# A change to a kernel

A Trainium2 kernel in raw Bass. Each change is traced through the code before it is run; then its result is given, and at the end why.

## The inputs

From the reference program:

~~~python
kernel_name = 'mk_gnn_ffn_d1_gnn_r32_4f9da9'
~~~

The reference program's inputs, by name, type and shape:

~~~text
x: float32 [3125, 256]
src: int32 [53125]
dst: int32 [53125]
L0_gnn_W_self: float32 [256, 256]
L0_gnn_W_neigh: float32 [256, 256]
L0_gnn_b: float32 [256]
L0_ffn_gate_w: float32 [256, 16]
L0_ffn_gate_b: float32 [16]
L0_ffn_w1: float32 [16, 256, 512]
L0_ffn_b1: float32 [16, 512]
L0_ffn_w2: float32 [16, 512, 256]
L0_ffn_b2: float32 [16, 256]
L0_ffn_gamma: float32 [256]
L0_ffn_beta: float32 [256]
~~~

## The kernel

This version passes the check below. Parts that the changes do not touch are left out, as marked.

~~~python
import concourse.bass as bass
from concourse import mybir
from contextlib import ExitStack
N = 3125
D = 256
E = 53125
NEXP = 16
F = 512
EPS = 1e-5
P = 128
KC = D // P
FC = F // P
BT = 125
NB = N // BT
GB = 5
NG = NB // GB
GT = GB * BT
ET = -(-E // P)
TPR = 8
ER = ET // TPR
ETP = ET + 8
QT = 4
QR = 4
RING = QT * QR
NIT = ET // RING
LAG = 2
AGGW = N + P + 9
FAR = 1.0e6
NWIN = -(-N // P)
WSS = 16.0
WS1 = 16.0
WS2 = 64.0
NITEM = NEXP + (2 * N - NEXP) // P
SKIP = 1 << 20
ARENA = 7680
NTHR = -(-N // P)
FETCH_AHEAD = 6
def build(nc, x, src, dst, w_self, w_neigh, gnn_b, gate_w, gate_b, w1, b1, w2, b2, gamma, beta, out):
    f32, f16, i32, u32 = mybir.dt.float32, mybir.dt.float16, mybir.dt.int32, mybir.dt.uint32
    ALU = mybir.AluOpType
    ACT = mybir.ActivationFunctionType
    AX = mybir.AxisListType
    ctx = ExitStack()
    with ctx:
        def sb(name, shape, dt=f32):
            return ctx.enter_context(nc.sbuf_tensor(name, shape, dt))
        def sem(name):
            return ctx.enter_context(nc.semaphore(name))
        def dram(name, shape, dt=f32):
            return nc.dram_tensor(name, shape, dt, kind="Internal").ap()
        h_tab = dram("h_tab", [N, 2 * D], f16)
# ... lines 52 to 56 left out
        AGG = sb("AGG", [P, KC + 1, AGGW])
        ident = sb("ident", [P, P])
        ident16 = sb("ident16", [P, P], f16)
        iota = sb("iota", [P, P])
        iotap = sb("iotap", [P, 1])
# ... lines 62 to 66 left out
        ws = sb("ws", [P, 2, KC, D], f16)
        wn = sb("wn", [P, KC, D])
        gw = sb("gw", [P, KC, NEXP])
        brow = sb("brow", [1, D])
        gb_b = sb("gb_b", [BT, NEXP])
        beta_b = sb("beta_b", [BT, D])
        b1T = sb("b1T", [P, NEXP * FC])
        need = sb("need", [1, ER + 1])
# ... lines 75 to 82 left out
        irregular = sb("irregular", [1, 1], i32)
        arena = sb("arena", [P, ARENA])
        at = [0]
        def part(words):
            a = at[0]
            at[0] += words
            assert at[0] <= ARENA, at[0]
            return arena[:, a:a + words]
        pro = W2[:, :, :, :, :].rearrange("p e s c f -> p (e s c f)").bitcast(f32)
        X = pro[0:BT, 0:NB * D].rearrange("p (b d) -> p b d", d=D)
        H = pro[0:BT, NB * D:2 * NB * D].rearrange("p (b d) -> p b d", d=D)
        pr1 = W1[:, :, :, :, :].rearrange("p e s c f -> p (e s c f)").bitcast(f32)
        H16 = pr1[0:BT, 0:NB * D].bitcast(f16).rearrange("p (b a d) -> p b a d", a=2, d=D)
        o = NB * D
        L = TPR * P
        srow = pr1[0:ER, o:o + L].bitcast(i32)
        drow = pr1[0:ER, o + L:o + 2 * L].bitcast(i32)
        drow2 = pr1[0:ER, o + 2 * L:o + 3 * L].bitcast(i32)
        srowf = pr1[0:ER, o + 3 * L:o + 4 * L]
        drowf = pr1[0:ER, o + 4 * L:o + 5 * L]
        drowf2 = pr1[0:ER, o + 5 * L:o + 6 * L]
        o += 6 * L
        wsf = pr1[:, o:o + KC * D].rearrange("p (k d) -> p k d", d=D)
        b1rows = pr1[0:NEXP * FC, o + KC * D:o + KC * D + P]
        o += KC * D + P
        stats0 = pr1[0:BT, o:o + NB * 6].rearrange("p (b s) -> p b s", s=6)
        mv0 = pr1[0:BT, o + 200:o + 200 + NB * 2].rearrange("p (b s) -> p b s", s=2)
        rstd0 = pr1[0:BT, o + 260:o + 260 + NB]
        tmp0 = [pr1[0:BT, a:a + NB] for a in (o + 290, o + 320)]
        bmin = pr1[0:ER, o + 350:o + 351]
        bmax = pr1[0:ER, o + 351:o + 352]
        bad = pr1[0:ER, o + 352:o + 353]
        badf = pr1[0:1, o + 353:o + 354]
        lateness = pr1[0:1, o + 354:o + 355]
        late_row = pr1[0:1, o + 360:o + 360 + ER]
        wnf = pr1[:, o + 420:o + 420 + KC * D].rearrange("p (k d) -> p k d", d=D)
        assert o + 420 + KC * D <= NEXP * 2 * KC * F // 2
        msg = part(RING * D).bitcast(f16).rearrange("p (q u a d) -> p q u a d", u=QT, a=2, d=D)
        oh = part(2 * QT * P // 2).bitcast(f16).rearrange("p (h u c) -> p h u c", u=QT, c=P)
        wstg1 = W1[:, NEXP - 1, :, :, :].rearrange("p s c f -> p (s c f)").bitcast(f32)
        wstg2 = W2[:, NEXP - 1, :, :, :].rearrange("p s c f -> p (s c f)").bitcast(f32)
        srcT = part(ET).bitcast(i32)
        relT = part(ETP)
        base_row = part(ER).bitcast(i32)
# ... lines 127 to 139 left out
        BK = NB * 2
        CH = BK // NG
# ... lines 142 to 145 left out
        AFTER_GT = N + 1
        ag = [AFTER_GT]
        def spare(words):
            a = ag[0]
            ag[0] += words
            assert ag[0] <= (KC + 1) * AGGW, ag[0]
            return agg_f[:, a:a + words]
# ... lines 153 to 181 left out
        WPLACE = 2 * KC * F + 4 * FC * D
# ... lines 183 to 195 left out
        Z = [z.rearrange("p (b k d) -> p b k d", k=2, d=D) for z in late[0:NG]]
        late = late[NG:]
        Y = [late[c // 2][:, c % 2 * GB * D:(c % 2 + 1) * GB * D].rearrange("p (b d) -> p b d", d=D) for c in range(NG)]
# ... lines 199 to 207 left out
        PS = ctx.enter_context(nc.psum_tensor("PS", [P, 8, 512], f32))
# ... lines 209 to 221 left out
        p_sum = [PS[0:BT, 3 * s:3 * s + 3, :].rearrange("p n (h d) -> p (n h) d", d=D) for s in range(2)]
        const_loaded = sem("const_loaded")
        consts_made = sem("consts_made")
        edges_loaded = sem("edges_loaded")
        edge_pads = sem("edge_pads")
        x_loaded = [sem(f"x_loaded{c}") for c in range(NG)]
        h_made = sem("h_made")
        h_hi = sem("h_hi")
        h_lo = sem("h_lo")
        h_lo_dve = sem("h_lo_dve")
        flag_ready = sem("flag_ready")
        fb_staged = sem("fb_staged")
        fb_gathered = [sem(f"fb_gathered{u}") for u in range(TPR)]
# ... lines 235 to 238 left out
        h_stored = sem("h_stored")
        dve_step = sem("dve_step")
        waits_passed = sem("waits_passed")
        rows_ready = sem("rows_ready")
        edge_T = sem("edge_T")
        edge_out = sem("edge_out")
# ... lines 245 to 315 left out
        out_last = sem("out_last")
        out_stored = sem("out_stored")
        out_b = out.rearrange("(c b p) d -> c p b d", p=BT, b=GB)
        POOL_LOW = 3
        BANKED = [slice(b, min(b + 2, GB)) for b in range(0, GB, 2)]
        x_b = x.rearrange("(c b p) d -> c p b d", p=BT, b=GB)
        h_b = h_tab.rearrange("(c b p) d -> c p b d", p=BT, b=GB)
        DMA = 16
        def carry(engine):
            engine.sem_inc(waits_passed, 1)
        def counted_link(engine, signal, base):
            n = [0]
            def link(ins, alone=False):
                n[0] += 1
                ins.then_inc(signal, 1)
                engine.wait_ge(signal, base + n[0])
                if alone:
                    carry(engine)
            return link, n
        def rsqrt(v, link, var, tmp, y):
            link(v.tensor_scalar(tmp[0], var, EPS, None, ALU.add))
            link(v.tensor_scalar(tmp[1].bitcast(i32), tmp[0].bitcast(i32), 1, None, ALU.logical_shift_right))
            link(v.tensor_scalar(y.bitcast(i32), tmp[1].bitcast(i32), -1.0, float(0x5F3759DF), ALU.mult, ALU.add))
            for _ in range(3):
                link(v.scalar_tensor_tensor(tmp[1], y, -0.5, y, ALU.mult, ALU.mult))
                link(v.tensor_tensor(tmp[1], tmp[1], tmp[0], ALU.mult))
                link(v.scalar_tensor_tensor(y, tmp[1], 1.5, y, ALU.add, ALU.mult))
        def run_item(job, n, ahead, m):
            k = n + ahead
            if m is not None:
                job(k % 4, m + k // 4)
            elif 0 <= k < NITEM:
                job(k % 4, k // 4)
        block = ctx.enter_context(nc.Block())
        SPANS = [(0, LAG, "both", None), (LAG, LAG + 1, "both", "first"), (LAG + 1, NEXP - 1, "both", "block"),
                 (NEXP - 1, NEXP, "last w1", "block"), (NEXP, NIT - 1, None, "block"), (NIT - 1, NIT, None, "last")]
        LATE = [(1, LAG + 1, "both", False, False), (LAG + 1, LAG + 2, "both", True, False),
                (LAG + 2, NEXP, "both", True, True), (NEXP, NEXP + 1, "last w1", True, True), (NEXP + 1, NIT, None, True, True)]
        @block.sync
        def _(sp):
            full = ER - 1
            rest = E - full * L
            sp.wait_ge(edge_pads, 3)
            for t, a in ((srow, src), (drow, dst), (drow2, dst)):
                sp.dma_start(t[0:full, :], a[0:full * L].rearrange("(r c) -> r c", c=L)).then_inc(edges_loaded, DMA)
                sp.dma_start(t[full:ER, 0:rest], a[full * L:E].rearrange("(r c) -> r c", r=1)).then_inc(edges_loaded, DMA)
            for c in range(NG):
                sp.dma_start(X[:, c * GB:(c + 1) * GB, :], x_b[c]).then_inc(x_loaded[c], DMA)
            for t, a in ((wsf, w_self.rearrange("(k p) d -> p k d", p=P)),
                         (wnf, w_neigh.rearrange("(k p) d -> p k d", p=P)),
                         (gw[:, :, :], gate_w.rearrange("(k p) e -> p k e", p=P)),
                         (brow[:, :], gnn_b.rearrange("(a d) -> a d", a=1)),
                         (gb_b[:, :], gate_b.rearrange("(a d) -> a d", a=1).to_broadcast([BT, NEXP])),
                         (beta_b[:, :], beta.rearrange("(a d) -> a d", a=1).to_broadcast([BT, D])),
                         (b1rows, b1.rearrange("e (c f) -> (e c) f", f=P))):
                sp.dma_start(t, a).then_inc(const_loaded, DMA)
            for c in range(NG):
                if c < POOL_LOW:
                    sp.wait_ge(h_lo, c + 1)
                else:
                    sp.wait_ge(h_lo_dve, c - POOL_LOW + 1)
                sp.dma_start(h_b[c], H16[:, c * GB:(c + 1) * GB, :, :].rearrange("p b a d -> p b (a d)")).then_inc(h_stored, DMA)
            sp.wait_ge(h_stored, NG * DMA)
            sp.wait_ge(edge_out, 6)
            sp.sem_inc(w1_lo, 1)
            sp.sem_inc(w2_lo, 1)
            sp.sem_inc(hT_made, 1)
# ... lines 383 to 385 left out
            def block_load(j):
                sp.wait_ge(hT_made, j + 1)
                sp.dma_start(hx_h[0:BT, :, :], h_tab[bass.ds(j * BT, BT), :].rearrange("p (a d) -> p a d", a=2)).then_inc(hxh_loaded, DMA)
                sp.wait_ge(x1_made, j + 1)
                sp.dma_start(hx_x[0:BT, :], x[bass.ds(j * BT, BT), :]).then_inc(hxx_loaded, DMA)
            def block_store(j):
                sp.wait_ge(x1_ready, j + 1)
                sp.dma_start(xx_tab[bass.ds(j * BT, BT), :].rearrange("p (a d) -> p a d", a=2), xx[0:BT, :, :]).then_inc(xx_stored, DMA)
                sp.wait_ge(xt_lo, j + 1)
                carry(sp)
                sp.dma_start(xh_tab[bass.ds(j * BT, BT), :].rearrange("p (a d) -> p a d", a=2), xh[0:BT, :, :]).then_inc(xh_stored, DMA)
# ... lines 397 to 421 left out
            def xx_load(q):
                sp.dma_start(XX3[q][0:BT, :, :, :],
                             xx_tab[q * GT:(q + 1) * GT, :].rearrange("(b p) (a d) -> p b a d", p=BT, a=2)).then_inc(zx_loaded[q], DMA)
# ... lines 425 to 446 left out
        def _(pool):
            g = nc.gpsimd
            g.iota(iota[:, :], [[1, P]], base=0, channel_multiplier=0, allow_small_or_imprecise_dtypes=True).then_inc(consts_made, 1)
            g.iota(iotap[:, :], [[0, 1]], base=0, channel_multiplier=1, allow_small_or_imprecise_dtypes=True).then_inc(consts_made, 1)
            g.iota(need[0:1, 1:ER + 1], [[BT, NIT], [0, 2]], base=-BT * (LAG - 1), channel_multiplier=0,
                   allow_small_or_imprecise_dtypes=True).then_inc(consts_made, 1)
            g.memset(ident[:, :], 0.0).then_inc(consts_made, 1)
            g.memset(lower[:, :], 0.0).then_inc(consts_made, 1)
            g.memset(bias_one[:, :], WSS).then_inc(consts_made, 1)
            g.memset(ones16[:, :], 1.0).then_inc(consts_made, 1)
            pool.wait_ge(consts_made, 3)
            g.memset(need[0:1, 0:1], 0.0).then_inc(consts_made, 1)
            pool.wait_ge(consts_made, 8)
            g.affine_select(out=ident[:, :], in_=ident[:, :], compare_op=ALU.not_equal, fill=1.0,
                            base=0, pattern=[[-1, P]], channel_multiplier=1).then_inc(consts_made, 1)
            g.affine_select(out=lower[:, :], in_=lower[:, :], compare_op=ALU.is_ge, fill=1.0,
                            base=0, pattern=[[-1, BT]], channel_multiplier=1).then_inc(consts_made, 1)
            g.tensor_copy(iota16[:, :], iota[:, :]).then_inc(consts_made, 1)
            pool.wait_ge(consts_made, 11)
            g.tensor_copy(ident16[:, :], ident[:, :]).then_inc(consts_made, 1)
            g.tensor_copy(lower16[:, :], lower[:, :]).then_inc(consts_made, 1)
            pool.wait_ge(edges_loaded, 6 * DMA)
            g.tensor_copy(srowf, srow).then_inc(rows_ready, 1)
            g.memset(AGG[:, :, :], 0.0).then_inc(consts_made, 1)
            for c in range(POOL_LOW):
                bs = slice(c * GB, (c + 1) * GB)
                pool.wait_ge(h_hi, c + 1)
                g.tensor_tensor(H16[:, bs, 1, :], H[:, bs, :], H16[:, bs, 0, :], ALU.subtract).then_inc(h_lo, 1)
            pool.wait_ge(h_stored, NG * DMA)
            pool.wait_ge(flag_ready, 1)
            flag = pool.value_load(irregular[0:1, 0:1], min_val=0, max_val=1)
            with pool.If(flag == 1):
                with pool.Fori(0, NWIN) as w:
                    with pool.Fori(0, ER) as r:
                        pool.wait_ge(fb_staged, ER * w + r + 1)
                        carry(pool)
                        for j in range(TPR):
# ... lines 484 to 486 left out
            for q in range(NIT * QR):
                s = q % QR
                if q >= QR:
                    pool.wait_ge(quads_done, q + 1)
                for u in range(QT):
                    t = QT * q + u
# ... lines 493 to 510 left out
            def fetch(n):
                pool.wait_ge(x16_copied, n + 1)
                g.indirect_dma_start(xsr[:, n % 4, :].bitcast(f16), None, xh_tab[:, :],
                                     bass.IndirectOffsetOnAxis(ap=tok_of[:, n:n + 1], axis=0)).then_inc(xs_in[n % 4], DMA)
            def send(n):
                pool.wait_ge(yo_ready, n + 3)
                g.indirect_dma_start(z_tab[:, :], bass.IndirectOffsetOnAxis(ap=meta_of[:, n, 0:1].bitcast(i32), axis=0),
                                     yo[:, n % 4, :], None, bounds_check=2 * N - 1, oob_is_err=False).then_inc(yo_out[n % 4], DMA)
# ... lines 519 to 526 left out
            def add_x1(q):
                pool.wait_ge(scaled, q + 1)
                g.tensor_tensor(Y[q][0:BT, :, :], Y[q][0:BT, :, :], XX3[q][0:BT, :, 0, :], ALU.add).then_inc(out_ready, 1)
            def add_z(q):
                pool.wait_ge(zx_loaded[q], 2 * DMA)
                for bs in BANKED:
                    g.tensor_tensor(Z[q][0:BT, bs, 0, :], Z[q][0:BT, bs, 0, :], Z[q][0:BT, bs, 1, :], ALU.add).then_inc(z_added, 1)
            for q in range(NG - 1):
                add_z(q)
# ... lines 536 to 539 left out
        @block.scalar
        def _(act):
            a = nc.scalar
            act.wait_ge(edge_T, 1)
            a.activation(srcT[:, 0:ET].rearrange("p (r j) -> p j r", j=TPR), PS[:, 0:TPR, 0:ER], ACT.Copy).then_inc(edge_out, 1)
            a.activation(relT[:, 0:ET].rearrange("p (r j) -> p j r", j=TPR), PS[:, 0:TPR, P:P + ER], ACT.Copy).then_inc(edge_out, 1)
            a.activation(base_row[0:1, :], PS[0:1, 0, 2 * P:2 * P + ER], ACT.Copy).then_inc(edge_out, 1)
            a.activation(b1T[:, :], PS[:, 2, 2 * P:2 * P + NEXP * FC], ACT.Copy).then_inc(edge_out, 1)
            for c in range(NG):
                bs = slice(c * GB, (c + 1) * GB)
                act.wait_ge(h_made, c + 1)
                a.activation(H16[:, bs, 0, :], H[:, bs, :], ACT.Copy).then_inc(h_hi, 1)
            act.wait_ge(edge_out, 6)
            act.wait_ge(h_stored, NG * DMA)
            act.wait_ge(flag_ready, 1)
            flag = act.value_load(irregular[0:1, 0:1], min_val=0, max_val=1)
            with act.If(flag == 1):
                with act.Fori(0, NWIN) as w:
                    with act.Fori(0, ER) as r:
                        act.wait_ge(fb_done, ER * w + r + 1)
                        a.activation(stage[:, 0:2, :], srcT[:, bass.ds(TPR * r, TPR)].rearrange("p (h u) -> p h u", u=QT),
                                     ACT.Copy).then_inc(fb_staged, 1)
                act.wait_ge(fb_done, ER * NWIN + 1)
            def hT_out(j):
                act.wait_ge(hT_made, j + 2)
                a.activation(hT, p_hT[:, :, :, 0:BT], ACT.Copy).then_inc(hT_copied, 1)
            def xt_high(j):
                act.wait_ge(xt_made, j + 1)
                act.wait_ge(xh_stored, DMA * (j + 1))
                a.activation(xh[0:BT, 0, :], xx[0:BT, 1, :], ACT.Copy).then_inc(xt_hi, 1)
            def xtT_out(j):
                act.wait_ge(xtT_made, j + 1)
                a.activation(xtT, p_xT[:, :, 0:BT], ACT.Copy).then_inc(xtT_copied, 1)
            for lo, hi, weights, first, second in LATE:
                with act.Fori(lo, hi) as i:
# ... lines 575 to 605 left out
            def x_out(s, m):
                n = 4 * m + s
                act.wait_ge(x16_made, n + 1)
                act.wait_ge(l1_done, n + 1)
                a.activation(xT[:, s % 2, :, :, :], p_x16[s % 2], ACT.Copy).then_inc(x16_copied, 1)
            def relu(s, m):
                n = 4 * m + s
                act.wait_ge(l1_done, n + 3)
                act.wait_ge(w1_copied, n + 1)
                act.wait_ge(h_split, n + 1)
                for c in range(FC):
                    ins = a.activation(hr[:, s % 2, c * P:(c + 1) * P], p_h[s % 2][:, c * P:(c + 1) * P], ACT.Relu,
                                       bias=b1e[:, s % 2, c:c + 1], scale=1.0 / WS1)
                ins.then_inc(relu_done, 1)
            def high(s, m):
                n = 4 * m + s
                act.wait_ge(relu_done, n + 3)
                act.wait_ge(l2_done, n + 1)
                a.activation(hh[:, s % 2, :], hr[:, s % 2, :], ACT.Copy).then_inc(hi_split, 1)
            def weigh(s, m):
                n = 4 * m + s
                act.wait_ge(l2_done, n + 3)
                if m > 0:
                    act.wait_ge(yo_out[s], DMA * m)
                a.activation(yo[:, s, :], p_y[s % 2], ACT.Copy, scale=meta_of[:, n, 1:2]).then_inc(yo_ready, 1)
            act.wait_ge(items_ready, 1)
            act.sem_inc(relu_done, 2)
            act.sem_inc(yo_ready, 2)
            act.sem_inc(x16_copied, 4)
            def act_step(n, m=None):
                for job, ahead in ((x_out, 3), (relu, 2), (high, 2), (weigh, 0)):
                    run_item(job, n, ahead, m)
# ... lines 638 to 646 left out
        @block.tensor
        def _(pe):
            t = nc.tensor
            pe.wait_ge(consts_made, 14)
            pe.wait_ge(rows_ready, 3)
            for j in range(TPR):
                t.transpose(PS[:, j, 0:ER], srowf[:, j * P:(j + 1) * P], ident[0:ER, 0:ER])
                t.transpose(PS[:, j, P:P + ER], drowf[:, j * P:(j + 1) * P], ident[0:ER, 0:ER])
            t.transpose(PS[0:1, 0, 2 * P:2 * P + ER], bmin, ident[0:ER, 0:ER])
            t.transpose(PS[0:1, 1, 2 * P:2 * P + ER], bad, ident[0:ER, 0:ER])
            pe.wait_ge(const_loaded, 7 * DMA)
            ins = t.transpose(PS[:, 2, 2 * P:2 * P + NEXP * FC], b1rows, ident[0:NEXP * FC, 0:NEXP * FC])
            ins.then_inc(edge_T, 1)
            pe.wait_ge(edge_out, 6)
            pe.sem_inc(quads_done, QR)
            def tile_sums(bank, s, u, h, first, last):
                p = p_agg[bank]
                for k in range(KC):
                    for a in range(2):
                        t.matmul(p[:, k, :], msg[:, s, u, a, k * P:(k + 1) * P], oh[:, h, u, :],
                                 start=(first and a == 0), stop=(last and a == 1))
                return t.matmul(p[:, KC, :], ones16[:, :], oh[:, h, u, :], start=first, stop=last)
            pe.wait_ge(flag_ready, 1)
            flag = pe.value_load(irregular[0:1, 0:1], min_val=0, max_val=1)
            with pe.If(flag == 1):
# ... lines 672 to 679 left out
            def turn_h(j):
                pe.wait_ge(hxh_loaded, DMA * (j + 1))
                for a in range(2):
                    for k in range(KC):
                        ins = t.transpose(p_hT[:, a, k, 0:BT], hx_h[0:BT, a, k * P:(k + 1) * P], ident16[0:BT, 0:BT])
                ins.then_inc(hT_made, 1)
            def x1_sum(j):
                pe.wait_ge(hT_copied, j + 1)
                pe.wait_ge(x1_made, j + 1)
                t.matmul(p_x1, bias_one[:, :], brow[:, :], start=True, stop=False)
                for ha, wa in ((0, 0), (1, 0), (0, 1)):
                    for k in range(KC):
                        t.matmul(p_x1, hT[:, ha, k, :], ws[:, wa, k, :], start=False, stop=False)
                pe.wait_ge(mean_made, j + 1)
                for k in range(KC):
                    ins = t.matmul(p_x1, meanT[:, k, :], wn[:, k, :], start=False, stop=(k == KC - 1))
                ins.then_inc(x1_summed, 1)
            def turn_xt(j):
                pe.wait_ge(xt_made, j + 1)
                for k in range(KC):
                    ins = t.transpose(p_xT[:, k, 0:BT], xx[0:BT, 1, k * P:(k + 1) * P], ident[0:BT, 0:BT])
                ins.then_inc(xtT_made, 1)
            def gate(j):
                pe.wait_ge(xtT_copied, j + 1)
                for k in range(KC):
                    ins = t.matmul(p_lg, xtT[:, k, :], gw[:, k, :], start=(k == 0), stop=(k == KC - 1))
                ins.then_inc(logits, 1)
# ... lines 707 to 749 left out
            def turn(s, m):
                n = 4 * m + s
                pe.wait_ge(xs_in[s], DMA * (m + 1))
                pe.wait_ge(x16_copied, n + 3)
                v = xsr[:, s, :].bitcast(f16).rearrange("p (a k h) -> p a k h", a=2, k=KC)
                for h in range(2):
                    for k in range(KC):
                        ins = t.transpose(p_x16[s % 2][:, h, k, :], v[:, h, k, :], ident16[:, :])
                ins.then_inc(x16_made, 1)
            def up(s, m):
                n = 4 * m + s
                pe.wait_ge(w1_copied, n + 1)
                pe.wait_ge(x16_copied, n + 5)
                pe.wait_ge(relu_done, n + 1)
                for c in range(FC):
                    terms = [(wa, xa, k) for wa, xa in ((0, 0), (0, 1), (1, 0)) for k in range(KC)]
                    for y, (wa, xa, k) in enumerate(terms):
                        ins = t.matmul(p_h[s % 2][:, c * P:(c + 1) * P], w1e[:, s % 2, wa, k, c * P:(c + 1) * P],
                                       xT[:, s % 2, xa, k, :], start=(y == 0), stop=(y == len(terms) - 1))
                ins.then_inc(l1_done, 1)
            def down(s, m):
                n = 4 * m + s
                pe.wait_ge(w2_copied, n + 1)
                pe.wait_ge(h_split, n + 3)
                pe.wait_ge(yo_ready, n + 1)
                terms = [(h, wa, c) for h, wa in ((hh, 0), (hh, 1), (hl, 0)) for c in range(FC)]
                for y, (h, wa, c) in enumerate(terms):
                    ins = t.matmul(p_y[s % 2], h[:, s % 2, c * P:(c + 1) * P], w2e[:, s, wa, c, :],
                                   start=(y == 0), stop=(y == len(terms) - 1))
                ins.then_inc(l2_done, 1)
# ... lines 780 to 784 left out
            def pe_step(n, m=None):
                for job, ahead in ((turn, 3), (up, 2), (down, 0)):
                    run_item(job, n, ahead, m)
# ... lines 788 to 796 left out
            for q in range(NG):
# ... lines 798 to 801 left out
                for b in range(GB):
                    pe.wait_ge(z_added, len(BANKED) * q + b // 2 + 1)
                    t.matmul(p_sum[s][:, b, :], ident[0:BT, 0:BT], XX3[q][0:BT, b, 1, :], start=True, stop=False)
                    t.matmul(p_sum[s][:, b, :], ident[0:BT, 0:BT], Z[q][0:BT, b, 0, :], start=False, stop=False)
# ... lines 806 to 808 left out
        @block.vector
        def _(dve):
            v = nc.vector
            v.memset(srow, 0).then_inc(edge_pads, 1)
            v.memset(drow, int(FAR)).then_inc(edge_pads, 1)
            v.memset(drow2, 0).then_inc(edge_pads, 1)
            link, n0 = counted_link(dve, dve_step, 0)
            dve.wait_ge(edges_loaded, 6 * DMA)
            v.tensor_copy(drowf, drow)
            link(v.tensor_copy(drowf2, drow2))
            link(v.tensor_reduce(bmin, drowf, AX.X, ALU.min))
            link(v.tensor_reduce(bmax, drowf2, AX.X, ALU.max))
            v.tensor_scalar(drowf, drowf, bmin, None, ALU.subtract).then_inc(rows_ready, 1)
            link(v.tensor_scalar(bmax, bmax, bmin, None, ALU.subtract))
            v.tensor_scalar(bad, bmax, float(P) - 0.5, None, ALU.is_gt).then_inc(rows_ready, 1)
            v.memset(relT[:, ET:ETP], FAR)
            for c in range(NG):
                dve.wait_ge(x_loaded[c], DMA)
                bs = range(c * GB, (c + 1) * GB)
                for b in bs:
                    ins = v.bn_stats(stats0[:, b, :], X[:, b, :])
                link(ins)
                for b in bs:
                    ins = v.bn_aggr(mv0[:, b, :], stats0[:, b, :])
            link(ins)
            rsqrt(v, link, mv0[:, :, 1], tmp0, rstd0)
            for c in range(NG):
                for b in range(c * GB, (c + 1) * GB):
                    ins = v.tensor_scalar(H[:, b, :], X[:, b, :], mv0[:, b, 0:1], rstd0[:, b:b + 1], ALU.subtract, ALU.mult)
                ins.then_inc(h_made, 1)
            for c in range(POOL_LOW, NG):
                bs = slice(c * GB, (c + 1) * GB)
                dve.wait_ge(h_made, c + 1)
                dve.wait_ge(h_hi, c + 1)
                v.tensor_tensor(H16[:, bs, 1, :], H[:, bs, :], H16[:, bs, 0, :], ALU.subtract).then_inc(h_lo_dve, 1)
            dve.wait_ge(const_loaded, 7 * DMA)
            v.tensor_scalar(wn[:, :, :], wnf, WSS, None, ALU.mult).then_inc(edge_out, 1)
            link(v.tensor_scalar(ws[:, 0, :, :], wsf, WSS, None, ALU.mult))
            v.scalar_tensor_tensor(ws[:, 1, :, :], wsf, WSS, ws[:, 0, :, :], ALU.mult, ALU.subtract).then_inc(edge_out, 1)
            dve.wait_ge(edge_out, 6)
            dve.wait_ge(consts_made, 14)
            v.tensor_reduce(badf, PS[0:1, 1, 2 * P:2 * P + ER], AX.X, ALU.max)
            link(v.tensor_tensor(late_row, need[:, 0:ER], PS[0:1, 0, 2 * P:2 * P + ER], ALU.subtract))
            link(v.tensor_reduce(lateness, late_row, AX.X, ALU.max))
            link(v.tensor_scalar(lateness, lateness, 0.5, None, ALU.is_gt))
            link(v.tensor_tensor(badf, badf, lateness, ALU.max))
            v.tensor_copy(irregular[:, :], badf).then_inc(flag_ready, 1)
            dve.wait_ge(flag_ready, 1)
            def onehots(r, h, signal):
                v.tensor_tensor(oh[:, h, :, :], iota16[:, :].unsqueeze(1).to_broadcast([P, QT, P]),
                                relT[:, bass.ds(TPR * r + QT * h, QT)].unsqueeze(2).to_broadcast([P, QT, P]),
                                ALU.is_equal).then_inc(signal, 1)
            flag = dve.value_load(irregular[0:1, 0:1], min_val=0, max_val=1)
            with dve.If(flag == 1):
                dve.sem_inc(fb_done, 1)
                dve.sem_inc(fb_moved, 1)
                with dve.Fori(0, NWIN) as w:
                    with dve.Fori(0, ER) as r:
# ... lines 867 to 873 left out
                        win = AGG[:, :, bass.ds(base, P)]
                        v.tensor_tensor(win, win, p_agg[0], ALU.add).then_inc(fb_done, 1)
                    dve.wait_ge(fb_done, ER * w + ER + 1)
                    v.tensor_scalar(relT[:, 0:ET], relT[:, 0:ET], -float(P), None, ALU.add).then_inc(fb_moved, 1)
# ... lines 878 to 881 left out
            def quad_onehots(r, h, ahead):
                if ahead is not None:
                    dve.wait_ge(quads_done, ahead + 1 + QR)
                onehots(r, h, oh_ready)
            def add(i, g):
                r = 2 * i + g
                base = dve.value_load(base_row[0:1, bass.ds(r, 1)], min_val=0, max_val=N)
                dve.wait_ge(quads_done, 2 * r + 2 + QR)
                dve.wait_ge(adds_done, r + 2)
                win = AGG[:, :, bass.ds(base, P)]
                v.tensor_tensor(win, win, p_agg[g], ALU.add).then_inc(adds_done, 1)
# ... lines 893 to 895 left out
            def mean(j):
                link, _ = counted_link(dve, deg_step, 2 * j)
                link(v.tensor_scalar_max(deg, AGG[:, KC, bass.ds(j * BT, BT)], 1.0), alone=True)
                link(v.reciprocal(deg, deg))
                v.tensor_tensor(meanT, AGG[:, 0:KC, bass.ds(j * BT, BT)], deg.unsqueeze(1).to_broadcast([P, KC, BT]),
                                ALU.mult).then_inc(mean_made, 1)
            LN_STEPS = 15
# ... lines 903 to 918 left out
            def xt_low(j):
                dve.wait_ge(xt_hi, j + 1)
                v.tensor_tensor(xh[0:BT, 1, :], xx[0:BT, 1, :], xh[0:BT, 0, :], ALU.subtract).then_inc(xt_lo, 1)
# ... lines 922 to 1039 left out
            def load_w(s, m):
                n = 4 * m + s
                e = dve.value_load(items[0:1, bass.ds(n, 1)], min_val=0, max_val=NEXP - 1)
                dve.wait_ge(l1_done, n + 1)
                dve.wait_ge(relu_done, n + 1)
                v.tensor_copy(b1e[:, s % 2, :], b1T[:, bass.ds(e * FC, FC)])
                v.tensor_copy(w1e[:, s % 2, :, :, :].rearrange("p a k f -> p (a k f)"),
                              W1[:, bass.ds(e, 1), :, :, :].rearrange("p e a k f -> p (e a k f)")).then_inc(w1_copied, 1)
                if not (isinstance(m, int) and m == 0):
                    dve.wait_ge(l2_done, 4 * (m - 1) + s + 3)
                v.tensor_copy(w2e[:, s, :, :, :].rearrange("p a c d -> p (a c d)"),
                              W2[:, bass.ds(e, 1), :, :, :].rearrange("p e a c d -> p (e a c d)")).then_inc(w2_copied, 1)
            def split(s, m):
                n = 4 * m + s
                dve.wait_ge(hi_split, n + 1)
                v.tensor_tensor(hl[:, s % 2, :], hr[:, s % 2, :], hh[:, s % 2, :], ALU.subtract).then_inc(h_split, 1)
# ... lines 1056 to 1058 left out
            def dve_step_of(n, m=None):
                for job, ahead in ((load_w, 3), (split, 2)):
                    run_item(job, n, ahead, m)
# ... lines 1062 to 1089 left out
_INS = ["x", "src", "dst", "L0_gnn_W_self", "L0_gnn_W_neigh", "L0_gnn_b", "L0_ffn_gate_w", "L0_ffn_gate_b",
        "L0_ffn_w1", "L0_ffn_b1", "L0_ffn_w2", "L0_ffn_b2", "L0_ffn_gamma", "L0_ffn_beta"]
def kernel(**inputs):
# ... lines 1093 to 1098 left out
    for name in _INS:
        a = np.ascontiguousarray(inputs[name])
        arrays[f"in_{name}"] = a
        args.append(nc.dram_tensor(f"in_{name}", a.shape, mb.dt.from_np(a.dtype), kind="ExternalInput").ap())
    args.append(nc.dram_tensor("out_0", (N, D), mb.dt.float32, kind="ExternalOutput").ap())
# ... lines 1104 to 1107 left out
~~~

## The check

Each version is built for the chip and then run in the instruction-level simulator with its race detector on. The run must end, and the outputs must be finite and agree with the reference within bounds. A version can fail by a data race, a semaphore race, a deadlock, NaN or inf, wrong values, a read of memory that it has not written, or a refusal by the build. The simulator fills memory that was never written with NaN and refuses most reads of bytes that still belong to an earlier tile.

## Change 1, to the kernel above

~~~diff
--- before.py
+++ after.py
@@ -35,6 +35,13 @@
 ARENA = 7680
 NTHR = -(-N // P)
 FETCH_AHEAD = 6
+PSPLIT = 112
+PRO = [4, 6, 6, 6, 3]
+PRO_AT = [sum(PRO[:c]) for c in range(len(PRO) + 1)]
+NPRO = len(PRO)
+LASTROW = E - (ER - 1) * TPR * P
+PADS = TPR * P - LASTROW
+RSTEPS = 13
 def build(nc, x, src, dst, w_self, w_neigh, gnn_b, gate_w, gate_b, w1, b1, w2, b2, gamma, beta, out):
     f32, f16, i32, u32 = mybir.dt.float32, mybir.dt.float16, mybir.dt.int32, mybir.dt.uint32
     ALU = mybir.AluOpType
@@ -97,10 +104,8 @@
         L = TPR * P
         srow = pr1[0:ER, o:o + L].bitcast(i32)
         drow = pr1[0:ER, o + L:o + 2 * L].bitcast(i32)
-        drow2 = pr1[0:ER, o + 2 * L:o + 3 * L].bitcast(i32)
         srowf = pr1[0:ER, o + 3 * L:o + 4 * L]
         drowf = pr1[0:ER, o + 4 * L:o + 5 * L]
-        drowf2 = pr1[0:ER, o + 5 * L:o + 6 * L]
         o += 6 * L
         wsf = pr1[:, o:o + KC * D].rearrange("p (k d) -> p k d", d=D)
         b1rows = pr1[0:NEXP * FC, o + KC * D:o + KC * D + P]
@@ -108,6 +113,7 @@
         stats0 = pr1[0:BT, o:o + NB * 6].rearrange("p (b s) -> p b s", s=6)
         mv0 = pr1[0:BT, o + 200:o + 200 + NB * 2].rearrange("p (b s) -> p b s", s=2)
         rstd0 = pr1[0:BT, o + 260:o + 260 + NB]
+        nmr0 = pr1[0:BT, o + 960:o + 960 + NB]
         tmp0 = [pr1[0:BT, a:a + NB] for a in (o + 290, o + 320)]
         bmin = pr1[0:ER, o + 350:o + 351]
         bmax = pr1[0:ER, o + 351:o + 352]
@@ -115,8 +121,9 @@
         badf = pr1[0:1, o + 353:o + 354]
         lateness = pr1[0:1, o + 354:o + 355]
         late_row = pr1[0:1, o + 360:o + 360 + ER]
+        pad_far = pr1[:, o + 356:o + 357]
         wnf = pr1[:, o + 420:o + 420 + KC * D].rearrange("p (k d) -> p k d", d=D)
-        assert o + 420 + KC * D <= NEXP * 2 * KC * F // 2
+        assert o + 1000 <= NEXP * 2 * KC * F // 2
         msg = part(RING * D).bitcast(f16).rearrange("p (q u a d) -> p q u a d", u=QT, a=2, d=D)
         oh = part(2 * QT * P // 2).bitcast(f16).rearrange("p (h u c) -> p h u c", u=QT, c=P)
         wstg1 = W1[:, NEXP - 1, :, :, :].rearrange("p s c f -> p (s c f)").bitcast(f32)
@@ -222,13 +229,18 @@
         p_sum = [PS[0:BT, 3 * s:3 * s + 3, :].rearrange("p n (h d) -> p (n h) d", d=D) for s in range(2)]
         const_loaded = sem("const_loaded")
         consts_made = sem("consts_made")
-        edges_loaded = sem("edges_loaded")
-        edge_pads = sem("edge_pads")
-        x_loaded = [sem(f"x_loaded{c}") for c in range(NG)]
+        src_loaded = sem("src_loaded")
+        dst_loaded = sem("dst_loaded")
+        agg_zeroed = sem("agg_zeroed")
+        rel_padded = sem("rel_padded")
+        const_out = sem("const_out")
+        b1_T = sem("b1_T")
+        x_loaded = [sem(f"x_loaded{c}") for c in range(NPRO)]
+        x_stats = sem("x_stats")
+        rsqrt_steps = sem("rsqrt_steps")
         h_made = sem("h_made")
         h_hi = sem("h_hi")
         h_lo = sem("h_lo")
-        h_lo_dve = sem("h_lo_dve")
         flag_ready = sem("flag_ready")
         fb_staged = sem("fb_staged")
         fb_gathered = [sem(f"fb_gathered{u}") for u in range(TPR)]
@@ -316,10 +328,10 @@
         out_last = sem("out_last")
         out_stored = sem("out_stored")
         out_b = out.rearrange("(c b p) d -> c p b d", p=BT, b=GB)
-        POOL_LOW = 3
+        HALVES = [slice(0, PSPLIT), slice(PSPLIT, BT)]
         BANKED = [slice(b, min(b + 2, GB)) for b in range(0, GB, 2)]
-        x_b = x.rearrange("(c b p) d -> c p b d", p=BT, b=GB)
-        h_b = h_tab.rearrange("(c b p) d -> c p b d", p=BT, b=GB)
+        x_b = x.rearrange("(p b) d -> p b d", b=NB)
+        h_b = h_tab.rearrange("(p b) d -> p b d", b=NB)
         DMA = 16
         def carry(engine):
             engine.sem_inc(waits_passed, 1)
@@ -353,30 +365,17 @@
                 (LAG + 2, NEXP, "both", True, True), (NEXP, NEXP + 1, "last w1", True, True), (NEXP + 1, NIT, None, True, True)]
         @block.sync
         def _(sp):
-            full = ER - 1
-            rest = E - full * L
-            sp.wait_ge(edge_pads, 3)
-            for t, a in ((srow, src), (drow, dst), (drow2, dst)):
-                sp.dma_start(t[0:full, :], a[0:full * L].rearrange("(r c) -> r c", c=L)).then_inc(edges_loaded, DMA)
-                sp.dma_start(t[full:ER, 0:rest], a[full * L:E].rearrange("(r c) -> r c", r=1)).then_inc(edges_loaded, DMA)
-            for c in range(NG):
-                sp.dma_start(X[:, c * GB:(c + 1) * GB, :], x_b[c]).then_inc(x_loaded[c], DMA)
-            for t, a in ((wsf, w_self.rearrange("(k p) d -> p k d", p=P)),
-                         (wnf, w_neigh.rearrange("(k p) d -> p k d", p=P)),
-                         (gw[:, :, :], gate_w.rearrange("(k p) e -> p k e", p=P)),
-                         (brow[:, :], gnn_b.rearrange("(a d) -> a d", a=1)),
-                         (gb_b[:, :], gate_b.rearrange("(a d) -> a d", a=1).to_broadcast([BT, NEXP])),
-                         (beta_b[:, :], beta.rearrange("(a d) -> a d", a=1).to_broadcast([BT, D])),
-                         (b1rows, b1.rearrange("e (c f) -> (e c) f", f=P))):
-                sp.dma_start(t, a).then_inc(const_loaded, DMA)
-            for c in range(NG):
-                if c < POOL_LOW:
-                    sp.wait_ge(h_lo, c + 1)
-                else:
-                    sp.wait_ge(h_lo_dve, c - POOL_LOW + 1)
-                sp.dma_start(h_b[c], H16[:, c * GB:(c + 1) * GB, :, :].rearrange("p b a d -> p b (a d)")).then_inc(h_stored, DMA)
-            sp.wait_ge(h_stored, NG * DMA)
-            sp.wait_ge(edge_out, 6)
+            for c in range(NPRO):
+                bs = slice(PRO_AT[c], PRO_AT[c + 1])
+                for ps in HALVES:
+                    sp.dma_start(X[ps, bs, :], x_b[ps, bs, :]).then_inc(x_loaded[c], DMA)
+            for c in range(NPRO):
+                bs = slice(PRO_AT[c], PRO_AT[c + 1])
+                sp.wait_ge(h_lo, c + 1)
+                for ps in HALVES:
+                    sp.dma_start(h_b[ps, bs, :], H16[ps, bs, :, :].rearrange("p b a d -> p b (a d)")).then_inc(h_stored, DMA)
+            sp.wait_ge(h_stored, 2 * NPRO * DMA)
+            sp.wait_ge(const_out, 3)
             sp.sem_inc(w1_lo, 1)
             sp.sem_inc(w2_lo, 1)
             sp.sem_inc(hT_made, 1)
@@ -465,14 +464,12 @@
             pool.wait_ge(consts_made, 11)
             g.tensor_copy(ident16[:, :], ident[:, :]).then_inc(consts_made, 1)
             g.tensor_copy(lower16[:, :], lower[:, :]).then_inc(consts_made, 1)
-            pool.wait_ge(edges_loaded, 6 * DMA)
+            pool.wait_ge(src_loaded, 4 * DMA)
             g.tensor_copy(srowf, srow).then_inc(rows_ready, 1)
-            g.memset(AGG[:, :, :], 0.0).then_inc(consts_made, 1)
-            for c in range(POOL_LOW):
-                bs = slice(c * GB, (c + 1) * GB)
-                pool.wait_ge(h_hi, c + 1)
-                g.tensor_tensor(H16[:, bs, 1, :], H[:, bs, :], H16[:, bs, 0, :], ALU.subtract).then_inc(h_lo, 1)
-            pool.wait_ge(h_stored, NG * DMA)
+            for k in range(KC + 1):
+                g.memset(AGG[:, k, :], 0.0).then_inc(agg_zeroed, 1)
+            pool.wait_ge(h_stored, 2 * NPRO * DMA)
+            pool.wait_ge(edge_out, 3)
             pool.wait_ge(flag_ready, 1)
             flag = pool.value_load(irregular[0:1, 0:1], min_val=0, max_val=1)
             with pool.If(flag == 1):
@@ -540,17 +537,38 @@
         @block.scalar
         def _(act):
             a = nc.scalar
-            act.wait_ge(edge_T, 1)
-            a.activation(srcT[:, 0:ET].rearrange("p (r j) -> p j r", j=TPR), PS[:, 0:TPR, 0:ER], ACT.Copy).then_inc(edge_out, 1)
-            a.activation(relT[:, 0:ET].rearrange("p (r j) -> p j r", j=TPR), PS[:, 0:TPR, P:P + ER], ACT.Copy).then_inc(edge_out, 1)
-            a.activation(base_row[0:1, :], PS[0:1, 0, 2 * P:2 * P + ER], ACT.Copy).then_inc(edge_out, 1)
-            a.activation(b1T[:, :], PS[:, 2, 2 * P:2 * P + NEXP * FC], ACT.Copy).then_inc(edge_out, 1)
-            for c in range(NG):
-                bs = slice(c * GB, (c + 1) * GB)
+            full = ER - 1
+            wide = full // DMA * DMA
+            for t, e, signal in ((drow, dst, dst_loaded), (srow, src, src_loaded)):
+                act.dma_start(t[0:wide, :], e[0:wide * L].rearrange("(r c) -> r c", c=L)).then_inc(signal, DMA)
+                act.dma_start(t[wide:full, :], e[wide * L:full * L].rearrange("(r c) -> r c", c=L)).then_inc(signal, DMA)
+                act.dma_start(t[full:ER, 0:LASTROW], e[full * L:E].rearrange("(r c) -> r c", r=1)).then_inc(signal, DMA)
+                act.dma_start(t[full:ER, LASTROW:L], e[E - PADS:E].rearrange("(r c) -> r c", r=1)).then_inc(signal, DMA)
+            for t, e in ((wsf, w_self.rearrange("(k p) d -> p k d", p=P)),
+                         (wnf, w_neigh.rearrange("(k p) d -> p k d", p=P)),
+                         (gw[:, :, :], gate_w.rearrange("(k p) e -> p k e", p=P)),
+                         (brow[:, :], gnn_b.rearrange("(a d) -> a d", a=1)),
+                         (gb_b[:, :], gate_b.rearrange("(a d) -> a d", a=1).to_broadcast([BT, NEXP])),
+                         (beta_b[:, :], beta.rearrange("(a d) -> a d", a=1).to_broadcast([BT, D])),
+                         (b1rows, b1.rearrange("e (c f) -> (e c) f", f=P))):
+                act.dma_start(t, e).then_inc(const_loaded, DMA)
+            for c in range(NPRO):
+                bs = slice(PRO_AT[c], PRO_AT[c + 1])
+                act.wait_ge(x_stats, c + 1)
+                for b in range(PRO_AT[c], PRO_AT[c + 1]):
+                    ins = a.activation(H[:, b, :], X[:, b, :], ACT.Identity, bias=nmr0[:, b:b + 1], scale=rstd0[:, b:b + 1])
+                ins.then_inc(h_made, 1)
                 act.wait_ge(h_made, c + 1)
                 a.activation(H16[:, bs, 0, :], H[:, bs, :], ACT.Copy).then_inc(h_hi, 1)
-            act.wait_ge(edge_out, 6)
-            act.wait_ge(h_stored, NG * DMA)
+                if c == 0:
+                    act.wait_ge(edge_T, 1)
+                    a.activation(srcT[:, 0:ET].rearrange("p (r j) -> p j r", j=TPR), PS[:, 0:TPR, 0:ER], ACT.Copy).then_inc(edge_out, 1)
+                    a.activation(relT[:, 0:ET].rearrange("p (r j) -> p j r", j=TPR), PS[:, 0:TPR, P:P + ER], ACT.Copy).then_inc(edge_out, 1)
+                    a.activation(base_row[0:1, :], PS[0:1, 0, 2 * P:2 * P + ER], ACT.Copy).then_inc(edge_out, 1)
+            act.wait_ge(b1_T, 1)
+            a.activation(b1T[:, :], PS[:, 2, 2 * P:2 * P + NEXP * FC], ACT.Copy).then_inc(const_out, 1)
+            act.wait_ge(const_out, 3)
+            act.wait_ge(h_stored, 2 * NPRO * DMA)
             act.wait_ge(flag_ready, 1)
             flag = act.value_load(irregular[0:1, 0:1], min_val=0, max_val=1)
             with act.If(flag == 1):
@@ -647,17 +665,18 @@
         @block.tensor
         def _(pe):
             t = nc.tensor
-            pe.wait_ge(consts_made, 14)
+            pe.wait_ge(consts_made, 13)
             pe.wait_ge(rows_ready, 3)
             for j in range(TPR):
                 t.transpose(PS[:, j, 0:ER], srowf[:, j * P:(j + 1) * P], ident[0:ER, 0:ER])
                 t.transpose(PS[:, j, P:P + ER], drowf[:, j * P:(j + 1) * P], ident[0:ER, 0:ER])
             t.transpose(PS[0:1, 0, 2 * P:2 * P + ER], bmin, ident[0:ER, 0:ER])
-            t.transpose(PS[0:1, 1, 2 * P:2 * P + ER], bad, ident[0:ER, 0:ER])
+            ins = t.transpose(PS[0:1, 1, 2 * P:2 * P + ER], bad, ident[0:ER, 0:ER])
+            ins.then_inc(edge_T, 1)
             pe.wait_ge(const_loaded, 7 * DMA)
-            ins = t.transpose(PS[:, 2, 2 * P:2 * P + NEXP * FC], b1rows, ident[0:NEXP * FC, 0:NEXP * FC])
-            ins.then_inc(edge_T, 1)
-            pe.wait_ge(edge_out, 6)
+            t.transpose(PS[:, 2, 2 * P:2 * P + NEXP * FC], b1rows, ident[0:NEXP * FC, 0:NEXP * FC]).then_inc(b1_T, 1)
+            pe.wait_ge(edge_out, 3)
+            pe.wait_ge(const_out, 3)
             pe.sem_inc(quads_done, QR)
             def tile_sums(bank, s, u, h, first, last):
                 p = p_agg[bank]
@@ -809,50 +828,80 @@
         @block.vector
         def _(dve):
             v = nc.vector
-            v.memset(srow, 0).then_inc(edge_pads, 1)
-            v.memset(drow, int(FAR)).then_inc(edge_pads, 1)
-            v.memset(drow2, 0).then_inc(edge_pads, 1)
             link, n0 = counted_link(dve, dve_step, 0)
-            dve.wait_ge(edges_loaded, 6 * DMA)
-            v.tensor_copy(drowf, drow)
-            link(v.tensor_copy(drowf2, drow2))
-            link(v.tensor_reduce(bmin, drowf, AX.X, ALU.min))
-            link(v.tensor_reduce(bmax, drowf2, AX.X, ALU.max))
-            v.tensor_scalar(drowf, drowf, bmin, None, ALU.subtract).then_inc(rows_ready, 1)
+            dve.wait_ge(dst_loaded, 4 * DMA)
+            link(v.tensor_reduce(bmin, drow, AX.X, ALU.min))
+            v.tensor_scalar(drowf, drow, bmin, None, ALU.subtract).then_inc(rows_ready, 1)
+            link(v.tensor_reduce(bmax, drow, AX.X, ALU.max))
             link(v.tensor_scalar(bmax, bmax, bmin, None, ALU.subtract))
             v.tensor_scalar(bad, bmax, float(P) - 0.5, None, ALU.is_gt).then_inc(rows_ready, 1)
             v.memset(relT[:, ET:ETP], FAR)
-            for c in range(NG):
-                dve.wait_ge(x_loaded[c], DMA)
-                bs = range(c * GB, (c + 1) * GB)
-                for b in bs:
-                    ins = v.bn_stats(stats0[:, b, :], X[:, b, :])
-                link(ins)
-                for b in bs:
-                    ins = v.bn_aggr(mv0[:, b, :], stats0[:, b, :])
-            link(ins)
-            rsqrt(v, link, mv0[:, :, 1], tmp0, rstd0)
-            for c in range(NG):
-                for b in range(c * GB, (c + 1) * GB):
-                    ins = v.tensor_scalar(H[:, b, :], X[:, b, :], mv0[:, b, 0:1], rstd0[:, b:b + 1], ALU.subtract, ALU.mult)
-                ins.then_inc(h_made, 1)
-            for c in range(POOL_LOW, NG):
-                bs = slice(c * GB, (c + 1) * GB)
-                dve.wait_ge(h_made, c + 1)
+            def low(c):
+                bs = slice(PRO_AT[c], PRO_AT[c + 1])
                 dve.wait_ge(h_hi, c + 1)
-                v.tensor_tensor(H16[:, bs, 1, :], H[:, bs, :], H16[:, bs, 0, :], ALU.subtract).then_inc(h_lo_dve, 1)
+                v.tensor_tensor(H16[:, bs, 1, :], H[:, bs, :], H16[:, bs, 0, :], ALU.subtract).then_inc(h_lo, 1)
+            def edge_flags():
+                dve.wait_ge(consts_made, 13)
+                dve.wait_ge(edge_out, 3)
+                v.tensor_reduce(badf, PS[0:1, 1, 2 * P:2 * P + ER], AX.X, ALU.max)
+                v.tensor_scalar(pad_far, iotap[:, :], LASTROW % P - 0.5, FAR, ALU.is_gt, ALU.mult)
+                link(v.tensor_tensor(late_row, need[:, 0:ER], PS[0:1, 0, 2 * P:2 * P + ER], ALU.subtract))
+                link(v.tensor_reduce(lateness, late_row, AX.X, ALU.max))
+                v.tensor_tensor(relT[:, ET - 1:ET], relT[:, ET - 1:ET], pad_far, ALU.add).then_inc(rel_padded, 1)
+                link(v.tensor_scalar(lateness, lateness, 0.5, None, ALU.is_gt))
+                link(v.tensor_tensor(badf, badf, lateness, ALU.max))
+                v.tensor_copy(irregular[:, :], badf).then_inc(flag_ready, 1)
+            def rsqrt_step(c, k):
+                bs = slice(PRO_AT[c], PRO_AT[c + 1])
+                y, t0, t1 = rstd0[:, bs], tmp0[0][:, bs], tmp0[1][:, bs]
+                if k > 0:
+                    dve.wait_ge(rsqrt_steps, (RSTEPS - 1) * c + k)
+                if k == 0:
+                    ins = v.tensor_scalar(t0, mv0[:, bs, 1], EPS, None, ALU.add)
+                elif k == 1:
+                    ins = v.tensor_scalar(t1.bitcast(i32), t0.bitcast(i32), 1, None, ALU.logical_shift_right)
+                elif k == 2:
+                    ins = v.tensor_scalar(y.bitcast(i32), t1.bitcast(i32), -1.0, float(0x5F3759DF), ALU.mult, ALU.add)
+                elif k == RSTEPS - 1:
+                    v.scalar_tensor_tensor(nmr0[:, bs], mv0[:, bs, 0], -1.0, y, ALU.mult, ALU.mult).then_inc(x_stats, 1)
+                    return
+                elif k % 3 == 0:
+                    ins = v.scalar_tensor_tensor(t1, y, -0.5, y, ALU.mult, ALU.mult)
+                elif k % 3 == 1:
+                    ins = v.tensor_tensor(t1, t1, t0, ALU.mult)
+                else:
+                    ins = v.scalar_tensor_tensor(y, t1, 1.5, y, ALU.add, ALU.mult)
+                ins.then_inc(rsqrt_steps, 1)
+            for c in range(NPRO + 1):
+                k = RSTEPS if c == 0 else 0
+                if c < NPRO:
+                    dve.wait_ge(x_loaded[c], 2 * DMA)
+                    for b in range(PRO_AT[c], PRO_AT[c + 1]):
+                        ins = v.bn_stats(stats0[:, b, :], X[:, b, :])
+                        for _ in range(3 if k < RSTEPS else 0):
+                            if k < RSTEPS:
+                                rsqrt_step(c - 1, k)
+                                k += 1
+                while k < RSTEPS:
+                    rsqrt_step(c - 1, k)
+                    k += 1
+                if c < NPRO:
+                    link(ins)
+                    for b in range(PRO_AT[c], PRO_AT[c + 1]):
+                        ins = v.bn_aggr(mv0[:, b, :], stats0[:, b, :])
+                    link(ins)
+                if c >= 2:
+                    low(c - 2)
+                if c == 2:
+                    edge_flags()
+            low(NPRO - 1)
             dve.wait_ge(const_loaded, 7 * DMA)
-            v.tensor_scalar(wn[:, :, :], wnf, WSS, None, ALU.mult).then_inc(edge_out, 1)
+            v.tensor_scalar(wn[:, :, :], wnf, WSS, None, ALU.mult).then_inc(const_out, 1)
             link(v.tensor_scalar(ws[:, 0, :, :], wsf, WSS, None, ALU.mult))
-            v.scalar_tensor_tensor(ws[:, 1, :, :], wsf, WSS, ws[:, 0, :, :], ALU.mult, ALU.subtract).then_inc(edge_out, 1)
-            dve.wait_ge(edge_out, 6)
-            dve.wait_ge(consts_made, 14)
-            v.tensor_reduce(badf, PS[0:1, 1, 2 * P:2 * P + ER], AX.X, ALU.max)
-            link(v.tensor_tensor(late_row, need[:, 0:ER], PS[0:1, 0, 2 * P:2 * P + ER], ALU.subtract))
-            link(v.tensor_reduce(lateness, late_row, AX.X, ALU.max))
-            link(v.tensor_scalar(lateness, lateness, 0.5, None, ALU.is_gt))
-            link(v.tensor_tensor(badf, badf, lateness, ALU.max))
-            v.tensor_copy(irregular[:, :], badf).then_inc(flag_ready, 1)
+            v.scalar_tensor_tensor(ws[:, 1, :, :], wsf, WSS, ws[:, 0, :, :], ALU.mult, ALU.subtract).then_inc(const_out, 1)
+            dve.wait_ge(const_out, 3)
+            dve.wait_ge(rel_padded, 1)
+            dve.wait_ge(agg_zeroed, KC + 1)
             dve.wait_ge(flag_ready, 1)
             def onehots(r, h, signal):
                 v.tensor_tensor(oh[:, h, :, :], iota16[:, :].unsqueeze(1).to_broadcast([P, QT, P]),
~~~

### Trace

1. The diff, in order.
- Constants: PSPLIT=112, PRO=[4,6,6,6,3], PRO_AT=[0,4,10,16,22,25], NPRO=5. LASTROW=53125-51*1024=901, PADS=123, RSTEPS=13.
- Scratch: drops `drow2`, `drowf2`; adds `nmr0` and `pad_far`.
- Semaphores: splits `edges_loaded` and `edge_out`; adds `agg_zeroed`, `rel_padded`, `const_out`, `b1_T`, `x_stats`, `rsqrt_steps`.
- `x_b`, `h_b`: row p*25+b instead of chunked rows.
- sync: x loads and h stores by halves of the partitions.
- gpsimd: AGG cleared in three memsets; no low halves.
- scalar: issues edge and constant DMAs, makes H, copies edges after chunk 0, copies b1T last.
- tensor: `edge_T` comes before the b1 transpose, which signals `b1_T`.
- vector: pads through `pad_far`, rsqrt interleaved with `bn_stats`, all low halves, flags at c==2.

2. Scratch. o = 6400+6144+512+128 = 13184. `mv0` ends at o+250, `rstd0` o+285, the tmps o+315 and o+345. bmin through lateness take o+350..o+354. `pad_far` takes o+356, `late_row` o+360..o+411, `wnf` o+420..o+931, `nmr0` o+960..o+984. Nothing overlaps. o+1000=14184 is below 16384, and below `wstg1`, which starts at word 15*1024=15360.

3. Are all edge bytes written? ER=52, full=51, wide=48. The DMAs cover rows 0..47, rows 48..50, row 51 columns 0..900, and row 51 columns 901..1023 (123 elements). Each signal gets 4*16=64, and each waiter asks for `4 * DMA`. The pads copy edges 53002..53124, all in row 51, whose first edge is 52224. The row's min and max therefore do not change, and the src pads are valid indices.

4. Are pads masked? Column 901 is j=7, partition 5. `iotap > 901%128-0.5 = 4.5` selects partitions 5..127 and multiplies by 1e6. The add goes to `relT[:, ET - 1:ET]`, tile 415, which is r=51, j=7. No one-hot matches, and 25 fallback windows subtract only 3200. `pad_far` is written before two `link` calls whose waits precede its reader. The Trainium skill's page on VectorE names a semaphore as one of the things that remove the stale same-engine read after write; the later counted instructions give it on an in-order engine. `iotap` is covered by `consts_made, 13`, and relT by `edge_out, 3`. `rel_padded` gates the one-hots.

5. Edge reductions. `drow` is int32 below 2^24, so min, max and subtract are exact in fp32. bmin is linked before the subtract, and bmax is linked twice before `bad`. `rows_ready` gets two from vector and one from gpsimd: 3.

6. `consts_made`: 7 first operations, need[0]=8, two selects and iota16=11, two copies=13. The printed waits of 14 became 13. AGG is now ordered for vector by `agg_zeroed, KC + 1` = 3.

7. x and h layout. Node p*25+b is read into X[p,b] and written to the same row of `h_tab`, so row order is preserved. Halves 0..111 and 112..124 cover 125 partitions. `x_loaded[c]` reaches 32 and is awaited at 32. `h_stored` reaches 10*16=160, and its printed waiters ask for the full count, so no partial fill can be mistaken.

8. rsqrt counts. Steps k=0..11 each add one, 12 per chunk. For c=0, k=1 waits for 1 and k=12 waits for 12. For c=4, k=1 waits for 49 and k=12 for 60. Step 2 makes the seed; 3-5, 6-8 and 9-11 are three Newton rounds; step 12 writes -mean*rstd and signals `x_stats`. k=0 has no wait, but its `mv0` comes from `link(ins)` of the preceding trip and its t0 slice is fresh.

9. Loop trips. c=0: no rsqrt. c=1: six stats, 3 steps after each of four and 1 after the fifth. c=4: three stats with 9 steps, then 4 in the `while`; `ins` still names the last bn_stats because the helper's `ins` is local, so it gets one increment. c=5: all 13 for chunk 4. Low calls: 0,1,2,3 at c=2..5, then 4. h_lo reaches 5.

10. ACT math and order. `Identity` with scale rstd and bias -mean*rstd gives (x-mean)*rstd. Per-partition pointer scale and bias are legal on ScalarE. X, rstd0 and nmr0 are complete through `x_stats`, since vector itself waited for x_loaded and step 11. `h_made` is waited before the H16 copy, and `h_hi` before `low`.

11. Does flags at c==2 close a cycle? Vector needs edge_out 3. ACT needs x_stats 1 (produced at c==1) and edge_T 1. Tensor needs consts 13 and rows_ready 3, produced before vector's x loop and by gpsimd from src DMAs. No link returns to c==2. b1_T depends only on DMAs. const_out gets ACT's one and vector's two, and every wait is for the total 3.

12. Overwriting of scratch. sync releases `w1_lo`, `w2_lo` after h stores and const_out 3. The b1 transpose follows all readers of srowf and drowf on tensor. Vector's final const_out operation follows the flag work in its FIFO. ACT, gpsimd, tensor and vector also wait for flag_ready. The weight staging lines are left out, but the staging views lie beyond this scratch.

13. PSUM bank 2. Before, the b1 transpose preceded `ins.then_inc(edge_T, 1)`. Now tensor, after signalling edge_T, waits only for `const_loaded, 7 * DMA` and writes `PS[:, 2, 2 * P:2 * P + NEXP * FC]`. ACT after edge_T reads `PS[:, 0:TPR, 0:ER]` and `PS[:, 0:TPR, P:P + ER]`, which include bank 2. Is the pair ordered? No semaphore orders it. The bytes are disjoint: columns 0..51 and 128..179 against 256..319. The Trainium skill's page on PSUM says simultaneous access by two engines to one bank and quadrant is an error even at different addresses.

14. Can they coincide? ACT reaches the copies after chunk 0 and chunk 1 loads, 13 chained vector steps, four Identity operations and a Copy. The constant DMAs are issued at ACT's start and total about 0.6 MB, beside 3.2 MB of x. The b1 transpose is one short instruction, likely finished well before those reads. Overlap is possible but not forced; a detector that demands bank order regardless of time would report it. DVE's reads of banks 0 and 1 follow edge_out 3 and do not meet the bank 2 accesses.

15. Byte contents, counts and liveness close. The riskiest new access is the b1 transpose into bank 2: its bytes are closed by `act.wait_ge(b1_T, 1)`, but its bank neighbours are ordered only by timing. The leaning is towards a pass, with a bank conflict reported as a race the main alternative.

Verdict before the run: it passes the check (chance of passing: 62 in 100).

### Result

The version failed with a data race.

~~~text
PsumBankConflict: PSUM bank conflict (core 0): Activation READ(PS) and the earlier PE WRITE(PS) both use PSUM bank 2, partitions 0-31, and nothing orders them: the earlier instruction is PE instruction #19 and engine Activation is only synchronized with PE instructions through #18.
Prior Instruction I-3613 :  PE Matmult wait:S[const_loaded]>=112 out=[dt.float32@PS_set+1280:[[4096, 128], [1, 64]]] in=[dt.float32@ident_set:[[128, 64], [1, 64]], dt.float32@W1_set+13056:[[16384, 64], [1, 128]]] start_tensor_calc=True stop_tensor_calc=True is_transpose=True tile_size=(64, 128) tile_position=(0, 0)  update:S[b1_T]++1
Current Instruction I-2317 : ACT Activation wait:S[edge_T]>=1 out=[dt.int32@arena_set+4608:[[7680, 128], [1, 8], [8, 52]]] in=[dt.float32@PS_set:[[4096, 128], [512, 8], [1, 52]], 0, 1, 0] func=ActivationFunctionType.Copy  update:S[edge_out]++1
~~~

## Trying a fix

Step 13 found this fault. PE instruction #19 is the b1 transpose at `PS_set+1280`, bank 2, signalling `b1_T`; Activation's bank 2 read waits only for `edge_T`, covering PE through #18. The existing `edge_out` wait belongs before that transpose.

~~~diff
--- before.py
+++ after.py
@@ -674,7 +674,7 @@
             ins = t.transpose(PS[0:1, 1, 2 * P:2 * P + ER], bad, ident[0:ER, 0:ER])
             ins.then_inc(edge_T, 1)
+            pe.wait_ge(edge_out, 3)
             pe.wait_ge(const_loaded, 7 * DMA)
             t.transpose(PS[:, 2, 2 * P:2 * P + NEXP * FC], b1rows, ident[0:NEXP * FC, 0:NEXP * FC]).then_inc(b1_T, 1)
-            pe.wait_ge(edge_out, 3)
             pe.wait_ge(const_out, 3)
             pe.sem_inc(quads_done, QR)
~~~

All three ACT copies complete before PE writes bank 2 again, and `b1_T` still orders the later b1T read. No cycle forms, because those copies need `edge_T`, already signalled, and the first `x_stats`, not `b1_T`. Counts stay unchanged. DVE reads only banks 0 and 1 meanwhile. The remaining risk is a second fault hidden by this early stop, particularly in the staging or edge lines left out. Chance of passing: 85 in 100.

The patched version passed the check.

The run confirms that the order added before the b1 transpose satisfies the check; the patched version was not run on a chip. The patch cures the fault. It gives up letting that transpose run before or beside the three ScalarE copies. Placing `act.wait_ge(b1_T, 1)` ahead of those copies would also order the pair, but would hold them for the constants. The forecast's remark on left-out lines was a guess.

## Why change 1 failed

The deciding rule is that two engines may not access one PSUM bank and quadrant at once, disjoint columns included; the message reports the missing order and the Trainium skill's PSUM page states the rule. In the starting kernel `edge_T` sat on the b1 transpose itself, so every ScalarE read followed it. The second copy, `PS[:, 0:TPR, P:P + ER]`, had the same exposure.

On a chip an actual overlap raises `PSUM_COLLISION` and can corrupt the read, by that page. Whether the two instructions meet in time was not run, but nothing in the failing version prevents it.

The trace in hindsight. Step 13 had the pair, its banks and columns, and "No semaphore orders it". Step 14 then weighed timing: the b1 transpose was "likely finished well before those reads". Probable timing was allowed to stand in for an order, although the same step said that a detector demanding bank order would report the pair. The check runs a race detector, so step 13 already decided the verdict. Step 15 repeated the error with "its bank neighbours are ordered only by timing" and still leaned to a pass.

Step 15 is right that `act.wait_ge(b1_T, 1)` closes the bytes of the later b1T copy; it gives the two earlier reads of bank 2 no order. Step 11's "b1_T depends only on DMAs" is too narrow: tensor first passes `pe.wait_ge(consts_made, 13)` and `pe.wait_ge(rows_ready, 3)`. Neither wait needs anything from vector's trip at c==2, so the step's conclusion that no cycle closes still holds.

To carry over. When a change moves a semaphore increment to an earlier TensorE instruction, list the PSUM banks that the instructions left behind it still write, and require a semaphore order against every other engine's access to the same bank and quadrant, disjoint columns included. Likely timing does not close such a pair.
